# A change to a kernel

A Trainium2 kernel in raw Bass. Each change is traced through the code before it is run; then its result is given, and at the end why.

## The inputs

From the reference program:

~~~python
kernel_name = 'mk_flamingo_gated_d1_seqx_r4_0db451'
~~~

The reference program's inputs, by name, type and shape:

~~~text
x: float32 [4, 1024, 256]
ctx_1024: float32 [4, 77, 256]
itok_BxS_0_511: int32 [4, 1024]
g_xattn: float32 [1]
g_ffn: float32 [1]
L0_xattn_Wq: float32 [256, 256]
L0_xattn_Wkv: float32 [512, 256]
L0_xattn_Wo: float32 [256, 256]
L0_ffn_W_in: float32 [256, 1024]
L0_ffn_b_in: float32 [1024]
L0_ffn_W_out: float32 [1024, 256]
L0_ffn_b_out: float32 [256]
~~~

## The kernel

This version passes the check below. Parts that the changes do not touch are left out, as marked.

~~~python
from contextlib import ExitStack
import concourse.bass as bass
from concourse import mybir
P = 128
ALU = mybir.AluOpType
ACT = mybir.ActivationFunctionType
AX = mybir.AxisListType
F32 = mybir.dt.float32
F16 = mybir.dt.float16
BF16 = mybir.dt.bfloat16
I16 = mybir.dt.int16
I32 = mybir.dt.int32
LN_EPS = 1e-5
AMAX_FLOOR = 1e-8
W_LEVELS = 127.0
# ... lines 16 to 19 left out
def flamingo_kernel(nc, x, ctx_kv, seg, g_xattn, g_ffn, w_q, w_kv, w_o, w_in, b_in, w_out, b_out, out):
    NB, LQ, D = x.shape
    LKV = ctx_kv.shape[1]
    F = w_in.shape[1]
    H, HD = 16, D // 16
    KW = 4
    U = LKV + KW - 1
    C = D // P
    FC = F // P
    TB = LQ // P
    NT = NB * TB
    NP = NT // 2
    NG = NT // 4
    GT = 4 * P
    SCALE = float(HD) ** -0.5
    with ExitStack() as ctx:
        def sem(name):
            return ctx.enter_context(nc.semaphore(name))
        base = (nc.sbuf_base + 63) // 64 * 64
        size = {F32: 4, I32: 4, F16: 2, BF16: 2, I16: 2}
        class Region:
            def __init__(self, start, length):
                self.at, self.end = start, start + length
            def put(self, name, shape, dt):
                n = size[dt]
                for d in shape[1:]:
                    n *= d
                off = (self.at + 31) // 32 * 32
                self.at = off + n
                assert self.at <= self.end, (name, self.at - self.end)
                return nc.alloc_sbuf_tensor_at(name, shape, dt, offset=off)
        HID = FC * GT * 4 * NG
# ... lines 52 to 56 left out
        a_r = Region(base, HID - XN2T)
        x2_r = Region(base + HID - XN2T, XN2T)
        pre_r = Region(base + HID - XN2T, XN2T)
# ... lines 60 to 65 left out
        win8 = keep_r.put("win8", [P, C, F], F16)
        wout8 = keep_r.put("wout8", [P, FC, D], F16)
        ident = keep_r.put("ident", [P, P], F32)
# ... lines 69 to 76 left out
        amax_wout = keep_r.put("amax_wout", [P, FC], F32)
        sc_win = keep_r.put("sc_win", [P, FC], F32)
        sc_wout = keep_r.put("sc_wout", [P, FC], F32)
        rel_wout = keep_r.put("rel_wout", [P, FC], F32)
        top_wout = keep_r.put("top_wout", [P, 3], F32)
# ... lines 82 to 86 left out
        consts = keep_r.put("consts", [P, 16], F32)
        ones = keep_r.put("ones", [P, P], F32)
        diag = keep_r.put("diag", [P, P], F32)
        onehot = a_r.put("onehot", [U, KW, NT * P], BF16)
        kvtab = a_r.put("kvtab", [U, NB, 2, 2 * D], F16)
        wqT = a_r.put("wqT", [P, C, D], F32)
        woT = a_r.put("woT", [P, C, D], F32)
# ... lines 94 to 116 stand in the diff
        wout_ld = pre2_r.put("wout_ld", [P, FC, D], F32)
        w_i16 = pre2_r.put("w_i16", [P, FC, D], I16)
        win_f16 = pre2_r.put("win_f16", [P, FC, D], F16)
# ... lines 120 to 122 left out
        kvp = keep_r.put("kvp", [U, 4, NB], F32)
# ... lines 124 to 132 left out
        bank23 = ctx.enter_context(nc.psum_tensor("bank23", [P, 1024], F32))
        bank45 = ctx.enter_context(nc.psum_tensor("bank45", [P, 1024], F32))
        bank67 = ctx.enter_context(nc.psum_tensor("bank67", [P, 1024], F32))
# ... lines 136 to 142 stand in the diff
        s_small, s_gate = sem("bin_loaded"), sem("gates_bout_loaded")
        s_ident0, s_ident, s_jo = sem("ident_zeroed"), sem("ident_ready"), sem("jo_ready")
        s_const = sem("consts_ready")
# ... lines 146 to 148 left out
        s_wqTp, s_wqT, s_woTp, s_woT = sem("wqT_in_psum"), sem("wqT_ready"), sem("woT_in_psum"), sem("woT_ready")
        s_kv, s_kvscale, s_kvhi, s_kvlo = sem("kv_in_psum"), sem("kv_scales"), sem("kv_hi_ready"), sem("kv_lo_ready")
        s_oh, s_neg = sem("onehot_ready"), sem("neg_ready")
        s_winTp, s_winq, s_w8p, s_w8 = sem("winT_in_psum"), sem("win_quantised"), sem("win8_in_psum"), sem("win8_ready")
        s_wout8, s_rel = sem("wout8_ready"), sem("wout_row_ratio")
# ... lines 154 to 161 stand in the diff
        s_qp, s_q = sem("q_in_psum"), sem("q_ready")
        s_kp, s_prod, s_red = sem("k_in_psum"), sem("qk_products"), sem("scores_summed")
        s_masked, s_smax, s_shift = sem("scores_masked"), sem("score_max"), sem("scores_shifted")
        s_exp, s_ssum, s_srec, s_p = sem("exp_ready"), sem("exp_sum"), sem("exp_sum_inv"), sem("probs_ready")
        s_vp, s_vc2 = sem("v_in_psum"), sem("v_copied")
        s_pv, s_pv2, s_o = sem("pv_products"), sem("pv_halves"), sem("o_tile_ready")
        s_oTp, s_oT, s_yp, s_x1 = sem("oT_in_psum"), sem("oT_ready"), sem("attn_out_in_psum"), sem("x1_ready")
        s_xn2, s_xn2Tp, s_xn2T = sem("xn2_ready"), sem("xn2T_in_psum"), sem("xn2T_ready")
# ... lines 170 to 177 left out
        s_wrow, s_wall = sem("wout_amax_diagonal"), sem("wout_amax_in_psum")
# ... lines 179 to 181 left out
        s_hused, s_acc, s_ys = sem("hidden_chunk_used"), sem("out_in_psum"), sem("out_scaled")
        s_base, s_out = sem("residual_stored"), sem("last_group_ready")
        s_stored = [sem("stored_even"), sem("stored_odd")]
# ... lines 185 to 191 stand in the diff
            return f - sum(a < f for a in ON_ACT)
        def first(u, n):
            return not isinstance(u, int) or u >= n
        block = ctx.enter_context(nc.Block())
        @block.sync
        def _(sp):
            sp.dma_start(ctx_ld[0:LKV, :, :], ctx_kv.rearrange("b j d -> j b d")).then_inc(s_ctx, 16)
            sp.dma_start(wkv_ld[:], w_kv.rearrange("(c p) d -> p c d", p=P)).then_inc(s_wkv, 16)
            sp.dma_start(xres[:, 0:TB, :], x_d[0]).then_inc(s_x[0], 16)
# ... lines 201 to 218 left out
        def _(pool):
# ... lines 220 to 230 left out
            def inv_std1(b):
                at = slice(b * TB, (b + 1) * TB)
                if b == 0:
                    pool.wait_ge(s_mv1, 1)
                    pool.tensor_tensor(ve1[:, at], mv1[:, at, 1], consts[:, 0:TB], ALU.add).then_inc(s_ve1, 1)
                else:
                    pool.wait_ge(s_ssq1, 2 * b)
                    pool.tensor_scalar(ve1[:, at], ssq1[:, at], 1.0 / D, LN_EPS, ALU.mult, ALU.add).then_inc(s_ve1, 1)
# ... lines 239 to 276 stand in the diff
                v = xres[:, 4 * g:4 * g + 4, :]
                pool.wait_ge(s_xq, min(g + 3, NG + 1))
                pool.tensor_tensor(v, v, bout[:].unsqueeze(1).broadcast_to([P, 4, D]), ALU.add).then_inc(s_x1b, 1)
            pool.wait_ge(s_base, 16 * (NG - 1))
            for g in range(NG - 1):
                b, t0 = g * 4 // TB, g * 4 % TB
                pool.wait_ge(s_ys, 4 * g + 4)
                pool.dma_start(out_d[b, :, t0:t0 + 4, :], y[g % 2][:], accum_op=ALU.add).then_inc(s_stored[g % 2], 16)
        @block.scalar
        def _(act):
# ... lines 287 to 290 left out
            act.dma_start(seg_t[:].rearrange("p (b t) -> p b t", b=NB), seg.rearrange("b (p t) -> p b t", p=P)).then_inc(s_segt, 16)
# ... lines 292 to 294 left out
            def copy(dst, src):
                return act.activation(dst, src, ACT.Copy)
            def hold(i):
                if not isinstance(i, int):
                    act.sem_inc(s_pace[1], 1)
            act.wait_ge(s_ctxTp, 1)
# ... lines 301 to 309 stand in the diff
                act.wait_ge(s_winsc, hf + 1)
                for f in range(hf * FC // 2, (hf + 1) * FC // 2):
                    at = f % (FC // 2) * D
                    ins = act.activation(w_i16[:, f, :], wide[hf][:, at:at + D], ACT.Copy, scale=sc_win[:, f:f + 1])
                ins.then_inc(s_winq, 1)
                act.wait_ge(s_winq, 2 * hf + 1)
                fs = slice(hf * FC // 2, (hf + 1) * FC // 2)
                copy(win_f16[:, fs, :], w_i16[:, fs, :]).then_inc(s_winq, 1)
            def norm2(u, k):
                if first(u, 2):
                    act.wait_ge(s_xn2Tp, u - 1)
                    act.wait_ge(s_xmax, u - 1)
                act.wait_ge(s_nb, u + 1)
                for t in range(2 if u < NP - 1 else 1):
                    ins = act.activation(xn2[k][:, t, :], xres[:, 2 * u + t, :], ACT.Identity,
                                         bias=nbias[k][:, t:t + 1], scale=rstd[k][:, t:t + 1])
                ins.then_inc(s_xn2, 1)
            def evac_oT(u, k):
# ... lines 328 to 344 stand in the diff
                copy(xn2T[:, u // 2, :, k * 2 * P:(k + 1) * 2 * P], ps_t.rearrange("p (c n) -> p c n", c=C)).then_inc(s_xn2T, 1)
            def evac_xT(u, k):
                act.wait_ge(s_xTp, u + 1)
                if first(u, 2):
                    act.wait_ge(s_qp, u - 1)
                copy(xT[k][:].rearrange("p c n -> p (c n)"), ps_t).then_inc(s_xT, 1)
            def evac_q(u, k):
                act.wait_ge(s_qp, u + 1)
                if first(u, 2):
                    act.wait_ge(s_prod, 2 * u - 2)
                act.wait_ge(s_rstd1, u // (TB // 2) + 1)
                for t in range(2):
# ... lines 357 to 362 stand in the diff
                if n:
                    act.wait_ge(s_ssq1, n)
                at = slice(b * TB + half * (TB // 2), b * TB + (half + 1) * (TB // 2))
                for t in range(at.start, at.stop):
                    ins = act.activation(unread[0][:, t % (TB // 2), :], xres[:, t, :], ACT.Copy, accum_out=sum1[:, t:t + 1])
                ins.then_inc(s_sum1, 1)
                act.wait_ge(s_sum1, n + 1)
                act.activation(nmean1[:, at], sum1[:, at], ACT.Copy, scale=-1.0 / D).then_inc(s_nmean1, 1)
                act.wait_ge(s_nmean1, n + 1)
                for t in range(at.start, at.stop):
# ... lines 373 to 402 stand in the diff
            kv_high(0)
            kv_high(1)
# ... lines 405 to 426 stand in the diff
            def gelu(g, k):
                for f in range(FC):
                    act.wait_ge(s_z, g * FC + f + 1)
                    hold(g)
                    bank = wide[f // 2 % 4][:, (f % 2) * 512:(f % 2) * 512 + GT]
                    act.activation(hidden[:, g, f, :], bank, ACT.Gelu, bias=bin_[:, f:f + 1],
                                   scale=zscale[:, f:f + 1]).then_inc(s_h, 1)
# ... lines 434 to 475 left out
        def _(pe):
# ... lines 477 to 490 left out
            def weight_T(dst, ld, landed, n, done):
                pe.wait_ge(landed, n)
                for r in range(C):
                    for c in range(C):
                        mm = pe.transpose(dst[:, c * D + r * P:c * D + (r + 1) * P], ld[:, r, c * P:(c + 1) * P], ident[:])
                mm.then_inc(done, 1)
            pe.wait_ge(s_ctxT, 2)
            pe.wait_ge(s_wkvT, 1)
            def project_kv(b):
                t, c0 = kv_ap[b]
                for c in range(C):
                    mm = pe.matmul(t[0:U, c0:c0 + 2 * D], ctxT[:, c, b * U:(b + 1) * U], wkvT[:, c, :],
                                   start=(c == 0), stop=(c == C - 1))
# ... lines 504 to 521 stand in the diff
                b = u // (TB // 2)
                for off in range(KW):
                    for part in range(2):
                        mm = pe.matmul(dst[:, off * D:(off + 1) * D],
                                       onehot[:, off, bass.ds(tile * P, P)], kvtab[:, b, part, col:col + D],
                                       start=(part == 0), stop=(part == 1))
                mm.then_inc(done, 1)
            def gather_k(u, t):
                n = 2 * u + t
                if first(n, 1):
                    pe.wait_ge(s_prod, n)
                gather(ps_k, 0, u, t, s_kp)
            def gather_v(u, t):
                n = 2 * u + t
                if first(n, 1):
                    pe.wait_ge(s_vc2, n)
                gather(ps_v, D, u, t, s_vp)
            def project(dst, src, w, done):
                for t in range(2):
                    for c in range(C):
                        mm = pe.matmul(dst[:, t * D:(t + 1) * D], src[:, c, t * P:(t + 1) * P], w[:, c, :],
                                       start=(c == 0), stop=(c == C - 1))
                mm.then_inc(done, 1)
            def attn_out(u, k):
                pe.wait_ge(s_oT, u + 1)
# ... lines 547 to 568 stand in the diff
                    for c in range(C):
                        mm = pe.transpose(ps_t[:, c * 2 * P + t * P:c * 2 * P + (t + 1) * P],
                                          xres[:, 2 * u + t, c * P:(c + 1) * P], ident[:])
                mm.then_inc(s_xTp, 1)
            def queries(u, k):
                pe.wait_ge(s_xT, u + 1)
                if first(u, 1):
                    pe.wait_ge(s_q, u)
# ... lines 577 to 598 stand in the diff
                        fc = hf * (FC // 2) + f
                        mm = pe.transpose(wide[hf][:, f * D + c * P:f * D + (c + 1) * P], win_ld[:, c, fc * P:(fc + 1) * P], ident[:])
                mm.then_inc(s_winTp, 1)
            def win_back(hf):
                pe.wait_ge(s_winq, 2 * hf + 2)
                w8p = bank67[:, hf * 512:(hf + 1) * 512].bitcast(F16).rearrange("p (c f) -> p c f", c=C)
                for f in range(FC // 2):
                    for c in range(C):
                        mm = pe.transpose(w8p[:, c, f * P:(f + 1) * P], win_f16[:, hf * (FC // 2) + f, c * P:(c + 1) * P], ident16[:])
                mm.then_inc(s_w8p, 1)
            transpose_x(0, 0)
            weight_T(ps_y, wo_ld, s_wo, 16, s_woTp)
            pe.wait_ge(s_wqT, 1)
            queries(0, 0)
            pe.wait_ge(s_woT, 1)
# ... lines 614 to 653 stand in the diff
            def expand(g, k):
                if first(g, 1):
                    pe.wait_ge(s_xq, g + 2)
                for f in range(FC):
                    if isinstance(g, int) and g == 0 and f % (FC // 2) == 0:
                        pe.wait_ge(s_w8, 2 * f // FC + 1)
# ... lines 660 to 705 left out
        def _(dve):
            chain = [0]
            def link(ins):
                chain[0] += 1
                ins.then_inc(s_vc, 1)
                dve.wait_ge(s_vc, chain[0])
# ... lines 712 to 725 left out
            def stats2(u, k):
                dve.wait_ge(s_x1, u + 1)
                for t in range(2):
                    ins = dve.bn_stats(bn2[k][:, t, :], xres[:, 2 * u + t, :])
                ins.then_inc(s_bn2, 1)
            def aggregate(u, k):
                dve.wait_ge(s_bn2, u + 1)
                if u >= 2:
                    dve.wait_ge(s_nb, u - 1)
# ... lines 735 to 740 stand in the diff
                    dve.wait_ge(s_xn2, u - 1)
                for t in range(2):
                    ins = dve.tensor_scalar(nbias[k][:, t:t + 1], mv[k][:, t, 0:1], rstd[k][:, t:t + 1], -1.0, ALU.mult, ALU.mult)
                ins.then_inc(s_nb, 1)
            def centre_wq():
# ... lines 746 to 750 left out
                ins.then_inc(s_wqc, 1)
            def qk(u, k, t):
                n = 2 * u + t
                dve.wait_ge(s_q, u + 1)
                dve.wait_ge(s_kp, n + 1)
                dve.tensor_tensor(prod[t][:], ps_k[:].rearrange("p (o d) -> p o d", o=KW),
                                  q[k][:, t, :].unsqueeze(1).broadcast_to([P, KW, D]), ALU.mult).then_inc(s_prod, 1)
# ... lines 758 to 780 stand in the diff
            def probs(u, k):
# ... lines 782 to 788 stand in the diff
                dve.wait_ge(s_p, NP)
                dve.tensor_tensor(prod[1][:].rearrange("p o (h d) -> p (o h) d", h=H), ps_v[:].rearrange("p (n d) -> p n d", d=HD),
                                  pr[k][:, 1].rearrange("p o h -> p (o h)").unsqueeze(2).broadcast_to([P, KW * H, HD]),
                                  ALU.mult).then_inc(s_lastpv, 1)
                dve.wait_ge(s_lastpv, 1)
                dve.wait_ge(s_oTp, u - 1)
                dve.tensor_reduce(o[k][:, 1, :], prod[1][:].rearrange("p o d -> p d o"), AX.X, ALU.add).then_inc(s_olast, 1)
            def residual(u, k):
                xv = xres[:, bass.ds(2 * u, 2), :].rearrange("p t d -> p (t d)")
                dve.wait_ge(s_yp, u + 1)
                hold(u)
                dve.scalar_tensor_tensor(out=xv, in0=ps_y, scalar=tanhs[:, 0:1], in1=xv, op0=ALU.mult,
                                         op1=ALU.add).then_inc(s_x1, 1)
            def largest(u, k):
                dve.wait_ge(s_xn2, u + 1)
# ... lines 804 to 859 stand in the diff
                dve.scalar_tensor_tensor(out=kvtab[:, b, 1, :], in0=t[0:U, c0:c0 + 2 * D], scalar=kvp[:, 2, b:b + 1],
                                         in1=kvtab[:, b, 0, :], op0=ALU.mult, op1=ALU.subtract).then_inc(s_kvlo, 1)
            def win_amax(hf):
                v = slice(hf * FC // 2, (hf + 1) * FC // 2)
                dve.wait_ge(s_winTp, hf + 1)
                link(dve.tensor_reduce(amax_win[:, v], wide[hf][:].rearrange("p (f d) -> p f d", f=FC // 2), AX.X, ALU.max,
                                       apply_absolute_value=True))
            def win_levels(hf):
                v = slice(hf * FC // 2, (hf + 1) * FC // 2)
                link(dve.tensor_scalar(amax_win[:, v], amax_win[:, v], AMAX_FLOOR, None, ALU.max))
                link(dve.reciprocal(sc_win[:, v], amax_win[:, v]))
                dve.tensor_scalar(sc_win[:, v], sc_win[:, v], W_LEVELS, None, ALU.mult).then_inc(s_winsc, 1)
            dve.wait_ge(s_wkvTp, 1)
# ... lines 873 to 881 stand in the diff
            dve.wait_ge(s_segt, 16)
            link(dve.tensor_scalar(seg_f[:], seg_t[:], 0.0, None, ALU.max))
            for off in range(KW):
# ... lines 885 to 933 stand in the diff
            win_amax(1)
            norm_bias(NP - 1, 1)
            dve.wait_ge(s_nb, NP)
            dve.wait_ge(s_xn2Tp, NP - 2)
            dve.tensor_scalar(xn2[1][:, 1, :], xres[:, 2 * NP - 1, :], rstd[1][:, 1:2], nbias[1][:, 1:2], ALU.mult,
                              ALU.add).then_inc(s_xn2b, 1)
# ... lines 940 to 1058 left out
~~~

## The check

Each version is built for the chip and then run in the instruction-level simulator with its race detector on. The run must end, and the outputs must be finite and agree with the reference within bounds. A version can fail by a data race, a semaphore race, a deadlock, NaN or inf, wrong values, a read of memory that it has not written, or a refusal by the build. The simulator fills memory that was never written with NaN and refuses most reads of bytes that still belong to an earlier tile.

## Change 1, to the kernel above

~~~diff
--- before.py
+++ after.py
@@ -94,23 +94,25 @@
         def pair(name, shape, dt=F32):
             return [a_r.put(f"{name}{i}", shape, dt) for i in range(2)]
         xT, q = pair("xT", [P, C, 2 * P]), pair("q", [P, 2, D])
-        prod, vsel = pair("prod", [P, KW, D]), pair("vsel", [P, KW, D])
+        prod = pair("prod", [P, KW, D])
+        vsel = [a_r.put(f"vsel{i}", [P, KW, D], F32) for i in range(4)]
         o, oT, xn2 = pair("o", [P, 2, D]), pair("oT", [P, C, 2 * P]), pair("xn2", [P, 2, D])
-        s, e, pr = pair("s", [P, 2, KW, H]), pair("e", [P, 2, KW, H]), pair("pr", [P, 2, KW, H])
+        pr = pair("pr", [P, 2, KW, H])
         smax, ssum, srec = pair("smax", [P, 2, H]), pair("ssum", [P, 2, H]), pair("srec", [P, 2, H])
         bn1 = a_r.put("bn1", [P, TB, 6], F32)
         mv1, ve1, rstd1 = a_r.put("mv1", [P, NT, 2], F32), a_r.put("ve1", [P, NT], F32), a_r.put("rstd1", [P, NT], F32)
         sum1, nmean1, ssq1 = a_r.put("sum1", [P, NT], F32), a_r.put("nmean1", [P, NT], F32), a_r.put("ssq1", [P, NT], F32)
-        unread = [a_r.put(f"unread{i}", [P, TB // 2, D], BF16) for i in range(2)]
         bn2 = pair("bn2_", [P, 2, 6])
         mv, ve, rstd, nbias = pair("mv", [P, 2, 2]), pair("ve", [P, 2]), pair("rstd", [P, 2]), pair("nbias", [P, 2])
         wq_mean = a_r.put("wq_mean", [P, C], F32)
         ctxT = a_r.put("ctxT", [P, C, NB * U], F32)
         wkvT = pre2_r.put("wkvT", [P, C, 2 * D], F32)
         seg_i = pre_r.put("seg_i", [U, NB * LQ], I32)
-        seg_b = pre_r.put("seg_b", [U, NB * LQ], BF16)
+        late_r = Region(pre_r.at, TB * D * 2)
+        unread = [late_r.put(f"unread{i}", [P, TB // 2, D], BF16) for i in range(2)]
         wkv_ld = pre_r.put("wkv_ld", [P, 2 * C, D], F32)
         ctx_ld = pre_r.put("ctx_ld", [U, NB, D], F32)
+        seg_b = pre_r.put("seg_b", [U, NB * LQ], BF16)
         wq_ld = pre2_r.put("wq_ld", [P, C, D], F32)
         wo_ld = pre2_r.put("wo_ld", [P, C, D], F32)
         win_ld = pre2_r.put("win_ld", [P, C, F], F32)
@@ -136,7 +138,8 @@
         wide = [bank01, bank23, bank45, bank67]
         ps_k, ps_v = bank01, bank23
         ps_t, ps_q = bank45[:, 0:512], bank45[:, 512:1024]
-        ps_o, ps_y = bank67[:, 0:512], bank67[:, 512:1024]
+        ps_w, ps_y = bank67[:, 0:512], bank67[:, 512:1024]
+        sc = [bank67[:, k * 2 * KW * H:(k + 1) * 2 * KW * H].rearrange("p (t o h) -> p t o h", t=2, o=KW) for k in range(2)]
         s_x = [sem(f"x_loaded{b}") for b in range(NB)]
         s_ctx, s_wkv, s_segb, s_segt = sem("ctx_loaded"), sem("wkv_loaded"), [sem(f"segb_loaded{b}") for b in range(NB)], sem("segt_loaded")
         s_wq, s_wo, s_win, s_wout = sem("wq_loaded"), sem("wo_loaded"), sem("win_loaded"), sem("wout_loaded")
@@ -154,8 +157,9 @@
         s_tanh = sem("tanh_ready")
         s_vc = sem("vector_setup_chain")
         s_bn1, s_mv1, s_ve1, s_rstd1 = sem("stats1_parts"), sem("mean_var1_ready"), sem("var1_eps_ready"), sem("rstd1_ready")
+        s_bn2 = sem("stats2_parts")
         s_sum1, s_nmean1, s_ssq1 = sem("x_sums"), sem("x_minus_means"), sem("x_square_sums")
-        s_bn2 = sem("stats2_parts")
+        s_segc = sem("segments_clamped")
         s_mv, s_ve, s_rstd, s_nb = sem("mean_var_ready"), sem("var_eps_ready"), sem("rstd_ready"), sem("norm_bias_ready")
         s_wqc = sem("wq_centred")
         s_xTp, s_xT = sem("xT_in_psum"), sem("xT_ready")
@@ -185,7 +189,8 @@
         s_last = [sem("last_half0_stored"), sem("last_half1_stored")]
         x_d = x.rearrange("b (p t) d -> b p t d", p=P)
         out_d = out.rearrange("b (p t) d -> b p t d", p=P)
-        kv_ap = [((bank23, bank67)[b // 2], b % 2 * 512) for b in range(NB)]
+        kv_ap = [(bank23, 0), (bank23, 512), (bank67, 512), (bank67, 512)]
+        kv_scaled = (1, 1, 2, 3)
         ON_ACT = (3, FC - 1)
         BIN_AT = NB * U
         def by_dve(f):
@@ -239,38 +244,44 @@
                 pool.wait_ge(s_ve1, b + 1)
                 pool.tensor_tensor(rstd1[:, at], ve1[:, at], consts[:, TB:2 * TB], ALU.pow).then_inc(s_rstd1, 1)
             def inv_std2(u, k):
-                pool.wait_ge(s_mv, u + 1)
+                pool.wait_ge(s_ve, u + 1)
                 if u >= 2:
                     pool.wait_ge(s_nb, u - 1)
                     pool.wait_ge(s_xn2, u - 1)
-                pool.tensor_tensor(ve[k][:], mv[k][:, :, 1], consts[:, 0:2], ALU.add).then_inc(s_ve, 1)
-                pool.wait_ge(s_ve, u + 1)
                 pool.tensor_tensor(rstd[k][:], ve[k][:], consts[:, TB:TB + 2], ALU.pow).then_inc(s_rstd, 1)
             def weigh_v(u, k, t):
                 n = 2 * u + t
-                v3 = vsel[t][:].rearrange("p o (h d) -> p (o h) d", h=H)
+                v = vsel[n % 4]
+                v3 = v[:].rearrange("p o (h d) -> p (o h) d", h=H)
                 pool.wait_ge(s_vc2, n + 1)
                 pool.wait_ge(s_p, u + 1)
                 pool.tensor_tensor(v3, v3, pr[k][:, t].rearrange("p o h -> p (o h)").unsqueeze(2).broadcast_to([P, KW * H, HD]),
                                    ALU.mult).then_inc(s_pv, 1)
                 pool.wait_ge(s_pv, n + 1)
-                pool.tensor_tensor(vsel[t][:, 0:2, :], vsel[t][:, 0:2, :], vsel[t][:, 2:4, :], ALU.add).then_inc(s_pv2, 1)
+                pool.tensor_tensor(v[:, 0:2, :], v[:, 0:2, :], v[:, 2:4, :], ALU.add).then_inc(s_pv2, 1)
                 pool.wait_ge(s_pv2, n + 1)
                 if first(u, 2):
                     pool.wait_ge(s_oTp, u - 1)
-                pool.tensor_tensor(o[k][:, t, :], vsel[t][:, 0, :], vsel[t][:, 1, :], ALU.add).then_inc(s_o, 1)
+                pool.tensor_tensor(o[k][:, t, :], v[:, 0, :], v[:, 1, :], ALU.add).then_inc(s_o, 1)
+            def clamp_seg(b):
+                pool.wait_ge(s_segb[b], 16)
+                pool.tensor_scalar(seg_b[:, b * LQ:(b + 1) * LQ].rearrange("u (t p) -> u t p", t=TB),
+                                   seg_i[:, b * LQ:(b + 1) * LQ].rearrange("u (p t) -> u t p", t=TB),
+                                   float(U - 1), 0.0, ALU.min, ALU.max).then_inc(s_segc, 1)
             def step(i, k):
+                if 2 <= i < NP + 2:
+                    weigh_v(i - 2, k, 0)
                 if 4 <= i < NP + 4:
                     inv_std2(i - 4, k)
-                if 2 <= i < NP + 2:
-                    weigh_v(i - 2, k, 0)
-                    if i < NP + 1:
-                        weigh_v(i - 2, k, 1)
+                if 2 <= i < NP + 1:
+                    weigh_v(i - 2, k, 1)
             pool.wait_ge(s_const, 3)
             inv_std1(0)
-            for i in range(NP + 4):
-                if i in (4, 6, 8):
-                    inv_std1(i // 2 - 1)
+            for b in range(1, NB):
+                clamp_seg(b)
+            for i in range(2, NP + 4):
+                if i in (4, 7, 10):
+                    inv_std1(i // 3)
                 step(i, i % 2)
             pool.wait_ge(s_bias, 1)
             for g in range(NG):
@@ -301,9 +312,9 @@
             copy(ctxT[:], bank67[:].rearrange("p (c n) -> p c n", c=C)[:, :, 0:NB * U]).then_inc(s_ctxT, 1)
             copy(bin_[:], bank67[:, BIN_AT:BIN_AT + FC]).then_inc(s_ctxT, 1)
             act.wait_ge(s_wqTp, 1)
-            copy(wqT[:].rearrange("p c d -> p (c d)"), ps_o).then_inc(s_wqT, 1)
+            copy(wqT[:].rearrange("p c d -> p (c d)"), ps_w).then_inc(s_wqT, 1)
             def kv_high(b):
-                act.wait_ge(s_kvscale, b // 2 + 1)
+                act.wait_ge(s_kvscale, kv_scaled[b])
                 t, c0 = kv_ap[b]
                 act.activation(kvtab[:, b, 0, :], t[0:U, c0:c0 + 2 * D], ACT.Copy, scale=kvp[:, 2, b:b + 1]).then_inc(s_kvhi, 1)
             def round_win(hf):
@@ -328,17 +339,16 @@
                 act.wait_ge(s_oTp, u + 1)
                 if first(u, 2):
                     act.wait_ge(s_yp, u - 1)
-                copy(oT[k][:].rearrange("p c n -> p (c n)"), ps_o).then_inc(s_oT, 1)
+                copy(oT[k][:].rearrange("p c n -> p (c n)"), ps_t).then_inc(s_oT, 1)
             def copy_v(u, t):
                 n = 2 * u + t
                 act.wait_ge(s_vp, n + 1)
-                if first(n, 2):
-                    act.wait_ge(s_o, n - 1)
-                copy(vsel[t][:].rearrange("p o d -> p (o d)"), ps_v[:]).then_inc(s_vc2, 1)
+                if first(n, 4):
+                    act.wait_ge(s_o, n - 3)
+                copy(vsel[n % 4][:].rearrange("p o d -> p (o d)"), ps_v[:]).then_inc(s_vc2, 1)
             def exp(u, k):
                 act.wait_ge(s_shift, u + 1)
-                act.activation(e[k][:].rearrange("p t o h -> p (t o h)"), s[k][:].rearrange("p t o h -> p (t o h)"),
-                               ACT.Exp, scale=SCALE).then_inc(s_exp, 1)
+                act.activation(sc[k], sc[k], ACT.Exp, scale=SCALE).then_inc(s_exp, 1)
             def evac_xn2T(u, k):
                 act.wait_ge(s_xn2Tp, u + 1)
                 hold(u)
@@ -357,6 +367,10 @@
                     ins = act.activation(q[k][:, t, :], ps_q[:, t * D:(t + 1) * D], ACT.Copy,
                                          scale=rstd1[:, 2 * u + t:2 * u + t + 1])
                 ins.then_inc(s_q, 1)
+            def keep_win8(hf):
+                act.wait_ge(s_w8p, hf + 1)
+                copy(win8[:, :, hf * F // 2:(hf + 1) * F // 2],
+                     bank67[:, hf * 512:(hf + 1) * 512].bitcast(F16).rearrange("p (c f) -> p c f", c=C)).then_inc(s_w8, 1)
             def stats1(b, half):
                 n = 2 * (b - 1) + half
                 act.wait_ge(s_x[b], 16)
@@ -373,30 +387,24 @@
                     ins = act.activation(unread[1][:, t % (TB // 2), :], xres[:, t, :], ACT.Square, bias=nmean1[:, t:t + 1],
                                          accum_out=ssq1[:, t:t + 1])
                 ins.then_inc(s_ssq1, 1)
-            def keep_win8(hf):
-                act.wait_ge(s_w8p, hf + 1)
-                copy(win8[:, :, hf * F // 2:(hf + 1) * F // 2],
-                     bank67[:, hf * 512:(hf + 1) * 512].bitcast(F16).rearrange("p (c f) -> p c f", c=C)).then_inc(s_w8, 1)
             def step(i, k):
                 on = lambda lag: lag <= i < NP + lag
-                if i == NP + 1:
-                    copy_v(i - 2, 0)
                 if on(2):
                     exp(i - 2, k)
-                if on(2) and i < NP + 1:
-                    copy_v(i - 2, 0)
+                if on(0):
+                    evac_xT(i, k)
+                if on(1):
+                    copy_v(i - 1, 0)
+                if on(6):
+                    evac_xn2T(i - 6, k)
                 if on(5):
-                    evac_xn2T(i - 5, 1 - k)
+                    norm2(i - 5, 1 - k)
+                if on(0):
+                    evac_q(i, k)
                 if on(3):
                     evac_oT(i - 3, 1 - k)
-                if on(2) and i < NP + 1:
-                    copy_v(i - 2, 1)
-                if on(0):
-                    evac_xT(i, k)
-                if on(4):
-                    norm2(i - 4, k)
-                if on(0):
-                    evac_q(i, k)
+                if on(1) and i < NP:
+                    copy_v(i - 1, 1)
             evac_xT(0, 0)
             act.wait_ge(s_woTp, 1)
             copy(woT[:].rearrange("p c d -> p (c d)"), ps_y).then_inc(s_woT, 1)
@@ -405,22 +413,29 @@
             evac_q(0, 0)
             act.wait_ge(s_gate, 48)
             act.activation(tanhs[:], gates[:], ACT.Tanh).then_inc(s_tanh, 1)
+            kv_high(2)
             step(1, 1)
-            kv_high(2)
+            stats1(1, 0)
             kv_high(3)
-            for i in range(2, NP + 2):
-                if 2 <= i < 2 * NB:
-                    stats1(i // 2, i % 2)
+            for i in range(2, NP + 1):
                 step(i, i % 2)
+                if i in (2, 4, 5, 7, 8):
+                    stats1((i + 2) // 3, 0 if i in (4, 7) else 1)
+            exp(NP - 1, 1)
+            evac_xn2T(NP - 5, 1)
+            norm2(NP - 4, 0)
+            evac_oT(NP - 2, 0)
+            evac_xn2T(NP - 4, 0)
+            norm2(NP - 3, 1)
             evac_oT(NP - 1, 1)
+            round_win(0)
             evac_xn2T(NP - 3, 1)
             norm2(NP - 2, 0)
-            round_win(0)
+            keep_win8(0)
             norm2(NP - 1, 1)
             evac_xn2T(NP - 2, 0)
-            keep_win8(0)
+            round_win(1)
             evac_xn2T(NP - 1, 1)
-            round_win(1)
             keep_win8(1)
             act.wait_ge(s_qxs, 1)
             act.activation(qx[:, 6:7], consts[:, 0:1], ACT.Gelu)
@@ -504,18 +519,17 @@
                 mm.then_inc(s_kv, 1)
             project_kv(0)
             project_kv(1)
-            weight_T(ps_o, wq_ld, s_wqc, 1, s_wqTp)
-            def transpose_o(u, k):
+            weight_T(ps_w, wq_ld, s_wqc, 1, s_wqTp)
+            def transpose_o(u, k, free):
                 if u < NP - 1:
                     pe.wait_ge(s_o, 2 * u + 2)
                 else:
                     pe.wait_ge(s_o, 2 * u + 1)
                     pe.wait_ge(s_olast, 1)
-                if first(u, 1):
-                    pe.wait_ge(s_oT, u)
+                pe.wait_ge(*free)
                 for t in range(2):
                     for c in range(C):
-                        mm = pe.transpose(ps_o[:, c * 2 * P + t * P:c * 2 * P + (t + 1) * P], o[k][:, t, c * P:(c + 1) * P], ident[:])
+                        mm = pe.transpose(ps_t[:, c * 2 * P + t * P:c * 2 * P + (t + 1) * P], o[k][:, t, c * P:(c + 1) * P], ident[:])
                 mm.then_inc(s_oTp, 1)
             def gather(dst, col, u, t, done):
                 tile = 2 * u + t
@@ -547,22 +561,19 @@
                 if first(u, 1):
                     pe.wait_ge(s_x1, u)
                 project(ps_y, oT[k], woT, s_yp)
-            def transpose_xn2(u, k):
+            def transpose_xn2(u, k, free):
                 pe.wait_ge(s_xn2, u + 1)
                 if u == NP - 1:
                     pe.wait_ge(s_xn2b, 1)
-                if isinstance(u, int) and u + 5 > NP:
-                    pe.wait_ge(s_xn2T, u)
-                else:
-                    pe.wait_ge(s_xT, u + 5)
+                pe.wait_ge(*free)
                 for t in range(2):
                     for c in range(C):
                         mm = pe.transpose(ps_t[:, c * 2 * P + t * P:c * 2 * P + (t + 1) * P], xn2[k][:, t, c * P:(c + 1) * P], ident[:])
                 mm.then_inc(s_xn2Tp, 1)
             def transpose_x(u, k):
                 pe.wait_ge(s_x[u // (TB // 2)], 16)
-                if first(u, 5):
-                    pe.wait_ge(s_xn2T, u - 4)
+                if u >= 4:
+                    pe.wait_ge(s_oT, u - 3)
                 elif u:
                     pe.wait_ge(s_xT, u)
                 for t in range(2):
@@ -577,22 +588,23 @@
                 project(ps_q, xT[k], wqT, s_qp)
             def step(i, k):
                 on = lambda lag: lag <= i < NP + lag
-                if on(2):
-                    gather_v(i - 2, 0)
-                if on(5):
-                    transpose_xn2(i - 5, 1 - k)
-                if on(3):
-                    transpose_o(i - 3, 1 - k)
-                if on(2):
-                    gather_v(i - 2, 1)
+                if on(0):
+                    transpose_x(i, k)
+                if on(1):
+                    gather_k(i - 1, 0)
+                    gather_v(i - 1, 0)
+                if on(6):
+                    transpose_xn2(i - 6, k, (s_xT, i + 1) if on(0) else (s_oT, i - 3))
+                if on(0):
+                    queries(i, k)
                 if on(1):
                     gather_k(i - 1, 1)
                 if on(3):
+                    transpose_o(i - 3, 1 - k, (s_xn2T, i - 5) if on(6) else (s_xT, i + 1))
+                if on(1):
+                    gather_v(i - 1, 1)
+                if on(3):
                     attn_out(i - 3, 1 - k)
-                if on(0):
-                    transpose_x(i, k)
-                    gather_k(i, 0)
-                    queries(i, k)
             def win_T(hf):
                 for f in range(FC // 2):
                     for c in range(C):
@@ -614,40 +626,39 @@
             project_kv(2)
             pe.wait_ge(s_oh, 1)
             pe.wait_ge(s_kvlo, 2)
-            gather_k(0, 0)
+            step(1, 1)
+            pe.wait_ge(s_kvlo, 3)
             project_kv(3)
-            step(1, 1)
             def spread(psum, ready, done):
                 pe.wait_ge(ready, 1)
                 pe.matmul(psum, ones[:], diag[:], start=True, stop=True).then_inc(done, 1)
-            pe.wait_ge(s_const, 3)
-            spread(ps_v[:, 0:P], s_wrow, s_wall)
-            pe.wait_ge(s_rel, 1)
             step(2, 0)
             pe.wait_ge(s_kvlo, NB)
             for i in range(3, NP + 1):
-                if 4 <= i <= NB + 1:
-                    pe.wait_ge(s_oh, i - 2)
+                if i % (TB // 2) == 1:
+                    pe.wait_ge(s_oh, i // (TB // 2) + 1)
                 step(i, i % 2)
-            gather_v(NP - 1, 0)
-            transpose_xn2(NP - 4, 0)
-            gather_v(NP - 1, 1)
+            pe.wait_ge(s_const, 3)
+            pe.wait_ge(s_q, NP)
+            spread(ps_q[:, 0:P], s_wrow, s_wall)
+            transpose_xn2(NP - 5, 1, (s_oT, NP - 2))
+            transpose_o(NP - 2, 0, (s_xn2T, NP - 4))
             pe.wait_ge(s_win, 16)
             pe.wait_ge(s_prod, 2 * NP)
             win_T(0)
-            transpose_o(NP - 2, 0)
             attn_out(NP - 2, 0)
-            transpose_o(NP - 1, 1)
+            transpose_xn2(NP - 4, 0, (s_oT, NP - 1))
+            transpose_o(NP - 1, 1, (s_xn2T, NP - 3))
             attn_out(NP - 1, 1)
-            transpose_xn2(NP - 3, 1)
+            transpose_xn2(NP - 3, 1, (s_oT, NP))
             pe.wait_ge(s_lastpv, 1)
             win_T(1)
-            transpose_xn2(NP - 2, 0)
-            pe.wait_ge(s_oT, NP)
+            transpose_xn2(NP - 2, 0, (s_xn2T, NP - 2))
+            pe.wait_ge(s_p, NP)
             win_back(0)
-            transpose_xn2(NP - 1, 1)
+            transpose_xn2(NP - 1, 1, (s_xn2T, NP - 1))
             pe.wait_ge(s_x1, NP)
-            pe.wait_ge(s_q, NP)
+            pe.wait_ge(s_rel, 1)
             spread(ps_q[:, 0:P], s_xall, s_qxr)
             win_back(1)
             pe.wait_ge(s_xn2T, NP)
@@ -735,6 +746,8 @@
                 for t in range(2):
                     ins = dve.bn_aggr(mv[k][:, t, :], bn2[k][:, t, :])
                 ins.then_inc(s_mv, 1)
+                dve.wait_ge(s_mv, u + 1)
+                dve.tensor_scalar(ve[k][:], mv[k][:, :, 1], LN_EPS, None, ALU.add).then_inc(s_ve, 1)
             def norm_bias(u, k):
                 dve.wait_ge(s_rstd, u + 1)
                 if u >= 2:
@@ -758,23 +771,23 @@
             def qk_sum(u, k, t):
                 n = 2 * u + t
                 dve.wait_ge(s_prod, n + 1)
-                dve.tensor_reduce(s[k][:, t].rearrange("p o h -> p (o h)"),
+                dve.tensor_reduce(sc[k][:, t].rearrange("p o h -> p (o h)"),
                                   prod[t][:].rearrange("p o (h d) -> p (o h) d", h=H), AX.X, ALU.add).then_inc(s_red, 1)
             def mask(u, k):
-                s3 = s[k][:].rearrange("p t o h -> p (t o) h")
+                s3 = sc[k].rearrange("p t o h -> p (t o) h")
                 dve.wait_ge(s_red, 2 * u + 2)
                 dve.tensor_tensor(s3, s3, neg[:, bass.ds(2 * u, 2), :].rearrange("p t o -> p (t o)").unsqueeze(2)
                                   .broadcast_to([P, 2 * KW, H]), ALU.add).then_inc(s_masked, 1)
             def score_max(u, k):
                 dve.wait_ge(s_masked, u + 1)
-                dve.tensor_reduce(smax[k][:], s[k][:].rearrange("p t o h -> p t h o"), AX.X, ALU.max).then_inc(s_smax, 1)
+                dve.tensor_reduce(smax[k][:], sc[k].rearrange("p t o h -> p t h o"), AX.X, ALU.max).then_inc(s_smax, 1)
             def shift(u, k):
                 dve.wait_ge(s_smax, u + 1)
-                dve.tensor_tensor(s[k][:], s[k][:], smax[k][:].unsqueeze(2).broadcast_to([P, 2, KW, H]),
+                dve.tensor_tensor(sc[k], sc[k], smax[k][:].unsqueeze(2).broadcast_to([P, 2, KW, H]),
                                   ALU.subtract).then_inc(s_shift, 1)
             def exp_sum(u, k):
                 dve.wait_ge(s_exp, u + 1)
-                dve.tensor_reduce(ssum[k][:], e[k][:].rearrange("p t o h -> p t h o"), AX.X, ALU.add).then_inc(s_ssum, 1)
+                dve.tensor_reduce(ssum[k][:], sc[k].rearrange("p t o h -> p t h o"), AX.X, ALU.add).then_inc(s_ssum, 1)
             def inv_sum(u, k):
                 dve.wait_ge(s_ssum, u + 1)
                 dve.reciprocal(srec[k][:], ssum[k][:]).then_inc(s_srec, 1)
@@ -782,7 +795,7 @@
                 dve.wait_ge(s_srec, u + 1)
                 if first(u, 2):
                     dve.wait_ge(s_pv, 2 * u - 2)
-                dve.tensor_tensor(pr[k][:], e[k][:], srec[k][:].unsqueeze(2).broadcast_to([P, 2, KW, H]),
+                dve.tensor_tensor(pr[k][:], sc[k], srec[k][:].unsqueeze(2).broadcast_to([P, 2, KW, H]),
                                   ALU.mult).then_inc(s_p, 1)
             def weigh_last(u, k):
                 dve.wait_ge(s_vp, 2 * NP)
@@ -804,56 +817,60 @@
                 hold(u)
                 dve.tensor_reduce(xmax[:, bass.ds(u, 1)], xn2[k][:].rearrange("p t d -> p (t d)"), AX.X, ALU.max,
                                   apply_absolute_value=True).then_inc(s_xmax, 1)
-            def step(i, k):
-                on = lambda lag: not isinstance(i, int) or lag <= i < NP + lag
+            def softmax_end(u, k):
+                exp_sum(u, k)
+                inv_sum(u, k)
+                probs(u, k)
+            def step(i, k, between=None):
+                on = lambda lag: lag <= i < NP + lag
+                if on(1):
+                    qk(i - 1, 1 - k, 0)
+                if on(5):
+                    norm_bias(i - 5, 1 - k)
+                if on(2):
+                    softmax_end(i - 2, k)
+                if on(1):
+                    qk_sum(i - 1, 1 - k, 0)
+                if between is not None:
+                    between()
                 if on(4):
+                    residual(i - 4, k)
                     stats2(i - 4, k)
-                if on(2):
-                    exp_sum(i - 2, k)
+                if on(1):
+                    qk(i - 1, 1 - k, 1)
                 if on(4):
                     aggregate(i - 4, k)
-                if on(2):
-                    inv_sum(i - 2, k)
-                    probs(i - 2, k)
                 if on(1):
-                    qk(i - 1, 1 - k, 0)
-                if on(4):
-                    norm_bias(i - 4, k)
-                if on(1):
-                    qk_sum(i - 1, 1 - k, 0)
-                    qk(i - 1, 1 - k, 1)
                     qk_sum(i - 1, 1 - k, 1)
-                if i == NP + 1:
-                    weigh_last(i - 2, k)
                 if on(5):
                     largest(i - 5, 1 - k)
                 if on(1):
                     mask(i - 1, 1 - k)
-                if on(3):
-                    residual(i - 3, 1 - k)
-                if on(1):
                     score_max(i - 1, 1 - k)
                     shift(i - 1, 1 - k)
-            def clamp_seg(b):
-                dve.wait_ge(s_segb[b], 16)
-                link(dve.tensor_scalar(seg_b[:, b * LQ:(b + 1) * LQ].rearrange("u (t p) -> u t p", t=TB),
-                                       seg_i[:, b * LQ:(b + 1) * LQ].rearrange("u (p t) -> u t p", t=TB),
+            def clamp_first_seg():
+                dve.wait_ge(s_segb[0], 16)
+                link(dve.tensor_scalar(seg_b[:, 0:LQ].rearrange("u (t p) -> u t p", t=TB),
+                                       seg_i[:, 0:LQ].rearrange("u (p t) -> u t p", t=TB),
                                        float(U - 1), 0.0, ALU.min, ALU.max))
             def make_onehot(b):
+                if b:
+                    dve.wait_ge(s_segc, b)
                 for off in range(KW):
                     ins = dve.tensor_scalar(onehot[:, off, b * LQ:(b + 1) * LQ], seg_b[:, b * LQ:(b + 1) * LQ],
                                             jo[:, off:off + 1], kvp[:, 3, b:b + 1], ALU.is_equal, ALU.mult)
                 ins.then_inc(s_oh, 1)
-            def kv_scales(b):
-                v = slice(b, b + 2)
-                dve.wait_ge(s_kv, b + 2)
-                link(dve.tensor_reduce(kvp[:, 0, v], kv_ap[b][0][0:U, :].rearrange("u (b n) -> u b n", b=2), AX.X, ALU.max,
+            def kv_scales(b, n):
+                v = slice(b, b + n)
+                t, c0 = kv_ap[b]
+                dve.wait_ge(s_kv, b + n)
+                link(dve.tensor_reduce(kvp[:, 0, v], t[0:U, c0:c0 + n * 512].rearrange("u (b n) -> u b n", b=n), AX.X, ALU.max,
                                        apply_absolute_value=True))
                 link(dve.tensor_scalar(kvp[:, 0, v], kvp[:, 0, v], 2.0 ** -96, None, ALU.max))
                 link(dve.tensor_scalar(kvp[:, 1, v].bitcast(I32), kvp[:, 0, v].bitcast(I32), POW2_BITS, None, ALU.bitwise_and))
                 link(dve.tensor_scalar(kvp[:, 3, v], kvp[:, 1, v], 1.0 / HALF_TOP, None, ALU.mult))
                 dve.reciprocal(kvp[:, 2, v], kvp[:, 3, v]).then_inc(s_kvscale, 1)
-                dve.wait_ge(s_kvscale, b // 2 + 1)
+                dve.wait_ge(s_kvscale, kv_scaled[b])
             def kv_low(b):
                 dve.wait_ge(s_kvhi, b + 1)
                 t, c0 = kv_ap[b]
@@ -873,9 +890,9 @@
             dve.tensor_copy(wkvT[:].rearrange("p c e -> p (c e)"), bank45[:]).then_inc(s_wkvT, 1)
             centre_wq()
             dve.wait_ge(s_jo, 1)
-            clamp_seg(0)
+            clamp_first_seg()
             stats1(0)
-            kv_scales(0)
+            kv_scales(0, 2)
             make_onehot(0)
             kv_low(0)
             kv_low(1)
@@ -885,49 +902,52 @@
                 ins = dve.tensor_scalar(neg[:, :, off], seg_f[:], float(off), NEG, ALU.is_lt, ALU.mult)
             ins.then_inc(s_neg, 1)
             dve.wait_ge(s_neg, 1)
-            step(1, 1)
-            kv_scales(2)
+            kv_scales(2, 1)
+            step(1, 1, between=lambda: kv_low(2))
+            kv_scales(3, 1)
+            step(2, 0, between=lambda: kv_low(3))
+            make_onehot(1)
+            dve.wait_ge(s_tanh, 1)
             def top_of(psum, ready, out):
                 dve.wait_ge(ready, 1)
                 link(dve.tensor_reduce(out, psum, AX.X, ALU.max))
-            dve.wait_ge(s_wout, 16)
-            dve.wait_ge(s_ident, 2)
-            link(dve.tensor_reduce(amax_wout[:], wout_ld[:], AX.X, ALU.max, apply_absolute_value=True))
-            link(dve.tensor_scalar(amax_wout[:], amax_wout[:], AMAX_FLOOR, None, ALU.max))
-            link(dve.tensor_reduce(top_wout[:, 0:1], amax_wout[:], AX.X, ALU.max))
-            dve.tensor_scalar(diag[:], ident[:], top_wout[:, 0:1], None, ALU.mult).then_inc(s_wrow, 1)
-            link(dve.reciprocal(sc_wout[:], amax_wout[:]))
-            link(dve.tensor_scalar(sc_wout[:], sc_wout[:], W_LEVELS, None, ALU.mult))
-            top_of(ps_v[:, 0:P], s_wall, top_wout[:, 1:2])
+            def wout_amax(hf):
+                v = slice(hf * FC // 2, (hf + 1) * FC // 2)
+                dve.wait_ge(s_wout, 16)
+                link(dve.tensor_reduce(amax_wout[:, v], wout_ld[:, v, :], AX.X, ALU.max, apply_absolute_value=True))
+            def wout_levels():
+                dve.wait_ge(s_ident, 2)
+                link(dve.tensor_scalar(amax_wout[:], amax_wout[:], AMAX_FLOOR, None, ALU.max))
+                link(dve.tensor_reduce(top_wout[:, 0:1], amax_wout[:], AX.X, ALU.max))
+                dve.tensor_scalar(diag[:], ident[:], top_wout[:, 0:1], None, ALU.mult).then_inc(s_wrow, 1)
+                link(dve.reciprocal(sc_wout[:], amax_wout[:]))
+                link(dve.tensor_scalar(sc_wout[:], sc_wout[:], W_LEVELS, None, ALU.mult))
+            for i in range(3, NP + 1):
+                step(i, i % 2)
+                if i in (6, 10):
+                    make_onehot(i // 3)
+                if i in (NP - 3, NP - 2):
+                    wout_amax(i - NP + 3)
+                if i == NP - 1:
+                    wout_levels()
+            norm_bias(NP - 4, 0)
+            softmax_end(NP - 1, 1)
+            residual(NP - 3, 1)
+            stats2(NP - 3, 1)
+            aggregate(NP - 3, 1)
+            weigh_last(NP - 1, 1)
+            top_of(ps_q[:, 0:P], s_wall, top_wout[:, 1:2])
             link(dve.reciprocal(top_wout[:, 2:3], top_wout[:, 1:2]))
             dve.tensor_scalar(rel_wout[:], amax_wout[:], top_wout[:, 2:3], None, ALU.mult).then_inc(s_rel, 1)
-            step(2, 0)
-            kv_low(2)
-            kv_low(3)
-            clamp_seg(1)
-            make_onehot(1)
-            dve.wait_ge(s_tanh, 1)
-            step(3, 1)
-            for i in range(4, NP + 1):
-                step(i, i % 2)
-                if i <= NB + 1:
-                    clamp_seg(i - 2)
-                    make_onehot(i - 2)
-            stats2(NP - 3, 1)
-            exp_sum(NP - 1, 1)
-            aggregate(NP - 3, 1)
-            inv_sum(NP - 1, 1)
-            probs(NP - 1, 1)
-            norm_bias(NP - 3, 1)
-            weigh_last(NP - 1, 1)
             largest(NP - 4, 0)
             residual(NP - 2, 0)
             stats2(NP - 2, 0)
             aggregate(NP - 2, 0)
+            norm_bias(NP - 3, 1)
             win_amax(0)
             win_levels(0)
+            largest(NP - 3, 1)
             norm_bias(NP - 2, 0)
-            largest(NP - 3, 1)
             residual(NP - 1, 1)
             stats2(NP - 1, 1)
             aggregate(NP - 1, 1)
~~~

### Trace

1. Hunks in order.
 - Allocation: `vsel` becomes four buffers, `s`/`e` vanish, `unread` moves to `late_r` over the bytes after `seg_i`, and `seg_b` moves behind `ctx_ld`.
 - PSUM: `ps_o` becomes `ps_w`, and `sc[0..1]` is laid on the first 256 fp32 of bank67.
 - Semaphores: `s_segc` is added and `s_bn2` is moved.
 - `kv_ap[2]` and `kv_ap[3]` both become bank67 at 512; `kv_scaled` is added.
 - Pool: `ve` moves to DVE, `vsel[n % 4]`, `clamp_seg` for b≥1.
 - ACT: oT read from `ps_t`, in-place `exp` on `sc`, new step order, new tail.
 - PE: `transpose_o` into `ps_t` with explicit `free` waits, new step order, `spread` moved to `ps_q`.
 - DVE: `sc` scores, `between`, the wout work spread over the loop.

2. Sizes: x has NB=4 by `kv_ap`; clamps at i//3 of 6 and 10 give b=2,3. `stats1` over (i+2)//3: i=2→b1 half1, 4→b2 h0, 5→b2 h1, 7→b3 h0, 8→b3 h1. With n=2(b−1)+half this is 0..5 including the earlier `stats1(1, 0)`. The pool `inv_std1(i // 3)` at 4, 7, 10 gives b=1,2,3. The calls cover every batch once. D=256 from one bank per two-tile `ps_q` (512 fp32), so C=2, HD=16, KW*H=64. `sc[k]` is 128 fp32, columns 0..127 and 128..255 of bank 6. TB//2 steps per batch: `i % (TB // 2) == 1` with `s_oh` at i//(TB//2)+1; `make_onehot` after steps 2, 6, 10 implies TB//2=4, NP=16, NT=32.

3. Is `seg_b` safe? Pool `clamp_seg` writes `seg_b` and reads `seg_i`; `unread` overlays `wkv_ld` starting at `pre_r.at` after `seg_i`. Size TB*D*2 = 8*256*2 = 4096 bytes; `wkv_ld` is 2*C*D*4 = 4096 bytes. So `unread` lies exactly over `wkv_ld`, given 32-byte alignment. `unread` is first written by `stats1(1, 0)` on ACT, after `step(1, 1)`. The readers of `wkv_ld` are the PE transposes behind `s_wkvTp`; DVE evacuates that and ACT's `kv_high(0)` waits on `s_kvscale`, which follows `s_kv`, which follows `wkvT`. Ordered transitively. `late_r` is used on both `unread[0]` and `[1]`, 2048 bytes each.

4. Does `pre_r` overlap x2 (`xn2T`)? Both start at base+HID−XN2T. `evac_xn2T(0)` at ACT step 6 writes `xn2T[:, 0]`, where `xn2T` is indexed by u//2, each of C*512 elements. If xn2T is F16, XN2T is NG*C*GT*2 = 8*2*512*2 = 16384 bytes, or 32768 in F32. `seg_i` is 4096*4 = 16384 bytes at the region's start. Earlier, the last `clamp_seg(3)` came from DVE after step 5. Now the pool clamps before its loop, so before it weighs anything; u=0 of xn2T needs `s_xn2`, thus `s_rstd` from pool, thus pool's earlier instructions. Those reads of `seg_i` carry `s_segc`, and DVE waits on it only at `make_onehot(b)`: b=1 after step 2, b=2 after step 6, b=3 after step 10.

5. `seg_b` and `unread` against `xn2T`: with F32 xn2T the 32 KiB span reaches bytes 16384..20480 (`unread`), 20480 upward (`ctx_ld`, 4*256*4 = 4096), then `seg_b` at 24576..32768. The 24576+8192 = 32768 bytes fits such a region exactly, so XN2T is at least 32768 and `xn2T` is F32 (its transposes evacuate fp32), or the region is this size. The question is whether xn2T writes for group u//2 strike `seg_b` or `unread` early. Layout [P, NG, C, GT] F32: each group is 2*512*4 = 4096 bytes per partition. Group g occupies 4096g. `seg_i` spans groups 0..3, `unread` group 4, `ctx_ld` group 5, `seg_b` groups 6..7. Group 4 is u=8,9, written at ACT step 14; `stats1` ends at step 8, on ACT itself in order with waits on `s_ssq1` except the last, which later readers wait for (`inv_std1(3)` waits `s_ssq1` 6). Group 6 is u=12, in the tail, and `make_onehot(3)` is after DVE step 10. Closed.

6. Does the clamped data exist before group 0 is written? `evac_xn2T(0)` at ACT step 6 needs `s_xn2Tp` 1, from `s_xn2` 1, from `s_nb` 1, from DVE `s_rstd` 1, from Pool `inv_std2(0)` in pool step 4, after all clamps in Pool order. Between them Pool `weigh_v` waits on its own semaphores. The Pool clamps' own completion reaches others through `s_segc`; DVE waits `s_segc` 1 after step 2, but clamps 2 and 3 are waited for only after steps 6 and 10. The clamp of b=1 reads `seg_i` bytes 4096..8191, b=2 8192..12287, b=3 12288..16383. Group 2 (u=4) is written at ACT step 10, needing `s_nb` 5 from DVE step 9, past the `s_segc` 2 wait; group 3 (u=6) at ACT step 12 needs DVE step 11, past the `s_segc` 3 wait. Group 1 (u=2) follows DVE step 7. Group 0 is clamped by DVE itself with `link`. Every byte range is ordered by semaphore.

7. `sc` in bank 6 against other engines. DVE writes `sc` in `qk_sum(0)`, first in DVE step 1, which precedes ACT `exp`. Within bank 6, `ps_w` was read by ACT's wqT copy (`s_wqT`), long before q. ACT `exp(u)` at ACT step u+2 reads and writes bank 6, while DVE runs ahead into step u+2: `qk(i-1, …, 0)` reads ps_k (bank 0/1) and writes SBUF; `norm_bias` is SBUF; then `softmax_end(i-2)` waits `s_exp`; only then `qk_sum` writes bank 6. So DVE and ACT never meet in bank 6. In step 3, `sc[0]` for u=2 is rewritten after `probs(0)`; `s_p` is not waited on by DVE there, but the `s_prod` wait in `qk_sum`, on the increment of a `qk` that DVE issues after `probs(0)`, covers the write after read. PE does not write bank 6 between `weight_T(ps_w)` and `win_back(0)`, which waits `s_p` NP. Bank 7 (`ps_y`, kv 2 and 3) is separate.

8. `kv_ap[2]` and `[3]` share bank 7. PE: `weight_T(ps_y, wo_ld)`, wait `s_woT`, `project_kv(2)`, then `step(1,1)`, wait `s_kvlo` 3, `project_kv(3)`. DVE: `kv_scales(2,1)` gives `s_kvscale` 2, matching `kv_scaled[2]`=2; `kv_low(2)` in step 1 waits `s_kvhi` 3. ACT: `kv_high(2)` before `step(1, 1)`. DVE step 1 begins with `qk(0,0,0)`, needing `s_kp` 1 from PE `step(1,1)`, not blocked. `between` needs only ACT's `kv_high(2)`. `qk(0,…,1)` needs `s_kp` 2 from PE step 1. PE step 1: `transpose_x(1)`, `gather_k(0,0)`, `gather_v(0,0)`, `queries(1)` needing `s_xT` 2 and `s_q` 1, `gather_k(0,1)` needing `s_prod` 1, `gather_v(0,1)` needing `s_vc2` 1. ACT step 1: `evac_xT(1)`, `copy_v(0,0)`, `evac_q(1)`, `copy_v(0,1)`. All proceed. `kv_low(3)` in DVE step 2 needs ACT `kv_high(3)`, after `stats1(1,0)`: `s_kvscale` 3 precedes. DVE step 2's `softmax_end(0)` needs `exp(0)`, in ACT step 2, after `kv_high(3)`. PE `step(2)` follows `project_kv(3)`. First attn_out is PE step 3, after `s_kvlo` 4, so `ps_y` is free.

9. `gather_v(0,0)` writes bank 2/3, formerly `kv_ap[0]`, `[1]`; the wait `s_kvlo` 2 covers. `gather_k(0,0)` likewise uses bank 0/1.

10. `ps_t` chain, steady state i=8 on PE: `transpose_x(8)` waits `s_oT` 5 (`transpose_o(4)` at step 7, its evacuation by ACT step 7). `transpose_xn2(2)` waits `s_xT` 9. `transpose_o(5)` waits `s_xn2T` 3. Each waits for the previous writer's evacuation. i=3: `transpose_x(3)` waits `s_xT` 3; `transpose_o(0)` waits `s_xT` 4; i=4 waits `s_oT` 1. i=6: `transpose_xn2(0)` waits `s_xT` 7, `transpose_o(3)` waits `s_xn2T` 1. i=16: `on(0)` false, `transpose_xn2(10)` waits `s_oT` 13 (`transpose_o(12)` at step 15), `transpose_o(13)` waits `s_xn2T` 11. Tail: xn2(11) waits `s_oT` 14; o(14) waits `s_xn2T` 12; xn2(12) `s_oT` 15; o(15) `s_xn2T` 13; xn2(13) `s_oT` 16; xn2(14) `s_xn2T` 14; xn2(15) `s_xn2T` 15. All match.

11. Bank 4 (ps_t) and bank 5 (ps_q) are different banks; `spread(ps_q)` waits `s_q` 16. `top_of` reads it, then `rel` gates the second spread. `win_T(0)` writes `wide[0]` = bank01, after `s_prod` 32; `win_T(1)` bank23 after `s_lastpv`; `ps_v`'s ACT copies precede via `s_vc2` order. Tail deadlock: DVE `weigh_last` waits `s_oTp` 14 (PE o(13), step 16) and `s_vp` 32. ACT `round_win(0)` sits after `evac_oT(15)` and needs `s_winsc` 1, which DVE issues after `norm_bias(13)`: needs `s_xn2` 12 and pool. `aggregate(14)` needs `residual(14)`, PE attn_out(14), which follows `win_T(0)`. `norm_bias(13)` needs `s_rstd` 14, Pool step 17, after `weigh_v(15,0)`. Pool `inv_std2(13)` waits `s_xn2` 12. ACT has issued `norm2(12)` (`NP - 4`) before. `largest(13)` needs `norm2(13)`, placed before `evac_oT(15)`. `norm2(14)` follows `round_win(0)` on ACT, and DVE `norm_bias(14)` follows `win_levels(0)`. `round_win(1)` needs `win_levels(1)`, left out but after `win_amax(1)`, which needs `win_T(1)`, after xn2(13).

12. DVE tail before `win_amax(1)`: `aggregate(15)` then `win_amax(1)`, `norm_bias(15)` waits `s_rstd` 16: Pool `inv_std2(15)` waits `s_xn2` 14, pool `s_nb` 14. `s_xn2` 15 comes from `norm2(14)`, fine. PE `win_back(0)` needs `round_win(0)`'s second copy; ACT `keep_win8(0)` follows. PE xn2(14) precedes `win_back(0)` and ACT evacuates xn2(14) after `norm2(15)`, which needs `s_nb` 16 and `s_xn2Tp` 14; nb 16 depends on `win_amax(1)` only. PE xn2(15) waits `s_xn2T` 15. No cycle.

13. `norm2(u)` waits `s_xmax` u−1: ACT step i does `norm2(i-5)`, needing `largest(i-7)`, in DVE step i−2. DVE step i's `norm_bias(i-5)` waits `s_xn2` i−6. Pool `inv_std2(i-4)` waits `s_xn2` i−5... for u=i−4, `s_xn2` u−1=i−5, ACT step i−1. `largest(i-5)` in DVE step i needs ACT step i `norm2`, which precedes `evac_q` there and needs `norm_bias(i-5)` of the same DVE step, earlier. ACT's `evac_xn2T(i-6)` before it needs PE xn2, after `gather_v(i-1,0)`, which waits `s_vc2` 2i−2. Closed.

14. `copy_v` ACT at step i waits `s_o` n−3: n=2(i−1), u=i−3's Pool output, pool step i−1. Pool `weigh_v(i-3)` needs `s_p` i−2 from DVE step i−1. ACT step i's copies follow `exp(i-2)`. The final `copy_v(15,0)`, n=30, waits 27, i.e. u=13, pool step 15. Fine. Pool step 16 `weigh_v(14)` and step 17 `weigh_v(15,0)`; `s_o` reaches 31 and `transpose_o(15)` waits 31.

15. `ve[k]` moves to DVE: `aggregate(u)` waits `s_nb` u−1, which follows `s_rstd` u−1, so the Pool read of `ve` is done. `pr[k]` is rewritten by `probs(u)` after `s_pv` 2u−2. `wout_ld` and `win_f16` positions in `pre2_r` depend on unseen offsets; `wout_amax` moves from early to steps 13 and 14, still before `w_i16` use in `round_win(0)`. The `s_wout` DMA issue is left out.

16. Forecast: the riskiest new access is the `sc` scores sharing bank 6 between DVE and ACT, closed by `dve.wait_ge(s_exp, u + 1)` in `softmax_end` standing before any `qk_sum` of that step. The bank 4 rota closes with its `free` counts, and no failing path appears in the printed lines. A pass is expected.

Verdict before the run: it passes the check (chance of passing: 75 in 100).

### Result

The version passed the check. It also gave the right result on a Trainium2 chip.

## Why change 1 passed

A near version failed with a data race:

~~~text
RaceCondition: Single-core race (core 0)
READ(sum1_108) without proper synchronization with prior op WRITE(sum1_108) which is Activation instruction #64, but this READ is only synchronized with Activation instructions through #59.
Prior Instruction I-697 : ACT Activation wait:S[x_loaded1]>=16 out=[dt.bfloat16@unread0_125_set:[[1024, 128], [1, 256]], dt.float32@sum1_108_set+8:[[32, 128], [1, 1]]] in=[dt.float32@xres_51_set+2048:[[8192, 128], [1, 256]], 0, 1, 0] func=ActivationFunctionType.Copy 
[cut]
~~~

From that version to this one:

~~~diff
--- before.py
+++ after.py
@@ -421,5 +421,5 @@
                 step(i, i % 2)
                 if i in (2, 4, 5, 7, 8):
-                    stats1((i + 1) // 3 if i > 2 else 1, 0 if i in (4, 7) else 1)
+                    stats1((i + 2) // 3, 0 if i in (4, 7) else 1)
             exp(NP - 1, 1)
             evac_xn2T(NP - 5, 1)
~~~

The place that could most easily break is the renumbered schedule of `stats1`. Each call derives its counts from `n = 2 * (b - 1) + half`, and `act.wait_ge(s_sum1, n + 1)` stands between the `sum1` writes and the `nmean1` activation that reads them. That holds only if the calls come in the order n = 0 to 5. Here `stats1(1, 0)`, then `stats1((i + 2) // 3, 0 if i in (4, 7) else 1)` at i = 2, 4, 5, 7, 8, give (1,0), (1,1), (2,0), (2,1), (3,0), (3,1).

The near version's expression gave (1,1), (1,0), (2,1), (2,0), (3,1) in the loop, so (1,0) ran twice. On the repeat n is 0, no `s_ssq1` wait is made, and `s_sum1` already stands at 2, so the wait for 1 passes at once. The message's write is the first tile of batch 1: `sum1_108_set+8`, `xres_51_set+2048` (8 × 256), waiting on `x_loaded1`. The reader is not printed; likely it is the repeat's `nmean1` activation, synchronised only through #59 while the write is #64.

The message, as printed, does not show the reader's engine. That order within ACT alone would not cover such a read agrees with the Trainium skill, whose page "VectorE: DVE Perf Modes" reports a ScalarE accumulator output read stale as the next instruction's `scale` operand when no semaphore stands between; the counts come from the code.

The trace in hindsight. The forecast was right. Step 2 decided it: it ran the new index by hand and got n = 0 to 5, each once, exactly what the near version breaks, though without quoting the `s_sum1` wait.

Step 12 is false at "nb 16 depends on `win_amax(1)` only". `norm_bias` also waits on `s_rstd` for 16, which comes from Pool's `inv_std2(15)` and its `s_xn2` wait for 14. No cycle results. Step 2 also mislabels the calls at 6 and 10 as clamps: they are `make_onehot(i // 3)` on DVE, while the clamps for b≥1 are Pool's `clamp_seg(b)` before its loop; its values b=2, 3 are right.

Steps 4 to 6 guess the dtype, layout and placement of `xn2T`, whose lines are left out. Steps 11 and 15 also rest on left-out lines. The pass settles the doubts over `ps_t`, bank 6 and the tail's deadlock for the simulator; the chip run separately gave the right result.

To carry over. When calls whose wait counts come from their indices are moved in a loop, list the calls with real numbers and check that each count occurs once and in order; a repeated count makes its wait pass at once, leaving even a same-engine read of ACT's accumulator output unordered.
